# A change to a kernel

A Trainium2 kernel in raw Bass. Each change is traced through the code before it is run; then its result is given, and at the end why.

## The inputs

From the reference program:

~~~python
kernel_name = 'mk_rec_standalone_d1_rec_r8_6bdfae'
_drawn_inputs = setup_inputs
def setup_inputs(seed: int=0):
    np.random.seed(seed)
    _w = jnp.asarray
    def _rec_inputs():
        import jax
        import jax.numpy as jnp
        _rk = jax.random.key(seed)
        r_M = -0.00340659 + 1.00146 * jax.random.normal(jax.random.fold_in(_rk, 1), (512, 512), jnp.float32)
        r_mask = jax.random.bernoulli(jax.random.fold_in(_rk, 2), 0.8999, (1, 512, 6250))
        return (r_M, r_mask)
    r_M, r_mask = _rec_inputs()
    def _L0_rec_setup():
        import jax, jax.numpy as jnp
        import numpy as np
        HEADS = 8
        DIM_HEADS = 64
        LN_EPS = 1e-05
        def layer_norm(x):
            mu = jnp.mean(x, axis=-1, keepdims=True)
            var = jnp.var(x, axis=-1, keepdims=True)
            return (x - mu) / jnp.sqrt(var + LN_EPS)
        key = jax.random.key(seed)
        ks = jax.random.split(key, 12)
        e, n, M_dim, d = (256, 6250, 512, 256)
        inner = HEADS * DIM_HEADS
        s = lambda fan: 1.0 / np.sqrt(fan)
        return {'M': jax.random.normal(ks[0], (e, M_dim), jnp.float32), 'x': jax.random.normal(ks[1], (n, d), jnp.float32), 'mask': jax.random.bernoulli(ks[2], 0.9, (1, e, n)), 'Wq': jax.random.normal(ks[3], (inner, M_dim), jnp.float32) * s(M_dim), 'Wkv': jax.random.normal(ks[4], (2 * inner, d), jnp.float32) * s(d), 'bkv': jax.random.normal(ks[5], (2 * inner,), jnp.float32) * 0.01, 'Wo': jax.random.normal(ks[6], (M_dim, inner), jnp.float32) * s(inner), 'bo': jax.random.normal(ks[7], (M_dim,), jnp.float32) * 0.01, 'W1': jax.random.normal(ks[8], (4 * M_dim, M_dim), jnp.float32) * s(M_dim), 'b1': jax.random.normal(ks[9], (4 * M_dim,), jnp.float32) * 0.01, 'W2': jax.random.normal(ks[10], (M_dim, 4 * M_dim), jnp.float32) * s(4 * M_dim), 'b2': jax.random.normal(ks[11], (M_dim,), jnp.float32) * 0.01}
    _L0_rec_all = _L0_rec_setup()
    _L0_rec_in = {k: v for k, v in _L0_rec_all.items() if k in ('x', 'Wq', 'Wkv', 'bkv', 'Wo', 'bo', 'W1', 'b1', 'W2', 'b2')}
    del _L0_rec_all
    return {'r_M': r_M, 'r_mask': r_mask, 'L0_rec_x': _L0_rec_in['x'], 'L0_rec_Wq': _L0_rec_in['Wq'], 'L0_rec_Wkv': _L0_rec_in['Wkv'], 'L0_rec_bkv': _L0_rec_in['bkv'], 'L0_rec_Wo': _L0_rec_in['Wo'], 'L0_rec_bo': _L0_rec_in['bo'], 'L0_rec_W1': _L0_rec_in['W1'], 'L0_rec_b1': _L0_rec_in['b1'], 'L0_rec_W2': _L0_rec_in['W2'], 'L0_rec_b2': _L0_rec_in['b2']}
def setup_inputs(seed=0):
    import zlib
    import numpy as np
    out = dict(_drawn_inputs(seed))
    spreads = {}
    factors = {'L0_rec_bkv': 5.271, 'L0_rec_bo': 5.614, 'L0_rec_b1': 8.0, 'L0_rec_b2': 6.723}
    for name, (base, spread) in spreads.items():
        noise = np.random.default_rng([zlib.crc32(name.encode()), seed]).standard_normal(out[name].shape)
        drawn = base * np.exp(spread * noise) if base else spread * noise
        out[name] = jnp.asarray(drawn.astype(out[name].dtype))
    for name, factor in factors.items():
        out[name] = (out[name] * factor).astype(out[name].dtype)
    return out
~~~

## The kernel

This version passes the check below. Parts that the changes do not touch are left out, as marked.

~~~python
from contextlib import ExitStack
import concourse.bass as bass
from concourse import mybir
from concourse.alu_op_type import AluOpType as ALU
ACT = mybir.ActivationFunctionType
F32 = mybir.dt.float32
F32R = mybir.dt.float32r
BF16 = mybir.dt.bfloat16
U8 = mybir.dt.uint8
P = 128
E = 512
N = 6250
D = 256
DM = 512
INNER = 512
HEADS = 8
DH = 64
FF = 2048
QT = E // P
PAIRS = HEADS // 2
U = 2 * QT
KT = 7
CHUNK = KT * P
CHUNKS = -(-N // CHUNK)
NPAD = CHUNKS * CHUNK
HALF = CHUNK // 2
TV = 2 * KT
FT = FF // P
DC = D // P
MC = DM // P
KEYS_AT = 3
BIG = 2.0 ** 100
EPS = 1e-5
HALVES = [(half, to) for half in range(2) for to in range(2)]
SCALE = DH ** -0.5
TERMS = ((0, 0), (0, 1), (1, 0))
V_SLOTS = -(-KT // 2)
PRE = 2
ACT_COPIES = (0, 1, 2, 4, 6, 8, 10, 12)
TP_USES = (TV + 1) // 3
BODY = PAIRS * U + V_SLOTS + PAIRS
def chunk_schedule(first, last):
    out = []
    def products(p, start, keys, ahead):
        done = start
        parts = [[] for _ in range(KT)]
        for n, k in enumerate(keys):
            parts[KEYS_AT + n].extend([("K", k, 0), ("H", k, 0)])
            parts[KEYS_AT + n + 1].append(("H", k, 1))
            parts[KEYS_AT + n + (1 if n + 1 < len(keys) else 2)].extend([("L", k, 0), ("L", k, 1)])
        while ahead < 2:
            out.append(("T", p, ahead))
            ahead += 1
        if p + 1 < PAIRS:
            out.append(("E", p + 1, start - 1))
        for k in range(KT):
            while ahead < min(TV, 2 * k + 4):
                out.append(("T", p, ahead))
                ahead += 1
            if p + 1 == PAIRS and last and k % 2 == 0 and k // 2 < p:
                out.extend([("G", k // 2, 0), ("B", k // 2, 0), ("D", k // 2, 0)])
            if k == 1:
                out.append(("Z", p, 0))
                if p == 0 and not last:
                    out.append(("X", 0, 0))
                if p > 0 and last:
                    out.append(("O", 0, p - 1))
            if p + 1 < PAIRS and done < U:
                for n in range(2):
                    if done < U:
                        out.extend([("S", p + 1, done)])
                        if done > start:
                            out.append(("E", p + 1, done - 1))
                        done += 1
                    if k == 0 and n == 0:
                        out.extend([("W", p, 0), ("W", p, 1)])
            elif p + 1 < PAIRS and k == KEYS_AT:
                out.append(("E", p + 1, U - 1))
            out.extend(parts[k])
            if ("W", p, 2 * k) not in out:
                out.extend([("W", p, 2 * k), ("W", p, 2 * k + 1)])
    def output(p):
        return [] if first and p < 0 else [("F", p, 0), ("A", p, 0)] + ([("N", p, 0)] if last and p >= 0 else [])
    for p in range(PAIRS):
        keys = (2, 3) if p == 0 else () if p == 1 or last else (PAIRS + p - 2,)
        copy = [] if first and p <= 1 else [("C", p - 2, 0)]
        if p == 1 and not first:
            out.extend([*copy, ("V", 0, 0), ("S", 1, 0), ("T", 0, 0),
                        ("V", 0, 1), *output(-1), ("S", 1, 1), ("E", 1, 0), ("T", 0, 1),
                        ("V", 0, 2), ("S", 1, 2), ("T", 0, 2), ("V", 0, 3), ("E", 1, 1), ("S", 1, 3), ("E", 1, 2)])
            products(0, 4, keys, 3)
            continue
        if first and p == 0:
            for i in range(U):
                out.extend([("S", 0, i)] + ([("V", 0, i // 2)] if i % 2 == 0 else []) + ([("E", 0, i - 1)] if i else []))
                if i in (1, 3):
                    k = keys[i // 2]
                    out.extend([("K", k, 0), ("H", k, 0), ("H", k, 1)])
                if i in (3, 7):
                    k = keys[i // 4]
                    out.extend([("L", k, 0), ("L", k, 1)])
            out.append(("E", 0, U - 1))
            continue
        out.extend([("S", p, 0), *copy, *output(p - 2), ("S", p, 1)])
        if first and p == 1:
            out.extend([("T", 0, 0), ("T", 0, 1), ("E", 1, 0)])
            products(0, 2, keys, 2)
        else:
            out.extend([("T", p - 1, 0), ("T", p - 1, 1), ("E", p, 0)])
            products(p - 1, 2, keys, 2)
    if last:
        tail = PAIRS - 1
        out.extend([("C", tail - 1, 0), *output(tail - 1)])
        products(tail, U, (), 0)
        out.extend([("C", tail, 0), ("Y", 0, 0), *output(tail), ("Y", 0, 1), ("G", tail, 0), ("B", tail, 0), ("D", tail, 0),
                    ("Y", 0, 2), ("R", 0, 0), ("R", 0, 1), ("R", 0, 2), ("Y", 0, 3), ("R", 0, 3)])
    return out
def build(nc, x, mask, mt, mn, wq, wk, wv, bk, bv, wo, bo, w1, b1, w2, b2, out):
    with ExitStack() as ctx:
        def sb(name, shape, dt, where=ctx):
            return where.enter_context(nc.sbuf_tensor(name, shape, dt))
        def psum(name, shape):
            return ctx.enter_context(nc.psum_tensor(name, shape, F32))
        def sem(name):
            return ctx.enter_context(nc.semaphore(name))
        slot = psum("slot", [P, 2, 2, 512])
        tail = psum("tail", [P, 4, 512])
        tp = tail[:, :3]
        outT = tail[:, 3]
        ident = sb("ident", [P, P], F32)
        q2 = [sb("q2_hi", [P, HEADS, E], F32R), sb("q2_lo", [P, HEADS, E], F32R)]
        acc = sb("acc", [P, PAIRS, QT, P], F32)
# ... lines 133 to 159 left out
        pre = att.enter_context(ExitStack())
        mt_raw = sb("mt_raw", [P, MC, E], F32, pre)
        wq_raw = sb("wq_raw", [P, MC, INNER], F32, pre)
        mt2 = [sb("mt_hi", [P, MC, E], F32R, pre), sb("mt_lo", [P, MC, E], F32R, pre)]
        wq2 = [sb("wq_hi", [P, MC, INNER], F32R, pre), sb("wq_lo", [P, MC, INNER], F32R, pre)]
        wk_raw = sb("wk_raw", [P, DC, INNER], F32, pre)
        wv_raw = sb("wv_raw", [P, DC, INNER], F32, pre)
# ... lines 167 to 170 left out
        m_res = sb("m_res", [P, QT, DM], F32)
        w1_raw = sb("w1_raw", [P, 2, MC, P], F32)
        w2_raw = sb("w2_raw", [P, 2, DM], F32)
        ao2 = [sb("ao_hi", [P, PAIRS, E], F32R), sb("ao_lo", [P, PAIRS, E], F32R)]
        w12 = [sb("w1_hi", [P, 2, MC, P], F32R), sb("w1_lo", [P, 2, MC, P], F32R)]
        w22 = [sb("w2_hi", [P, 2, DM], F32R), sb("w2_lo", [P, 2, DM], F32R)]
        norm = sb("norm", [P, QT, DM], F32)
        stats = sb("stats", [P, QT, 6], F32)
        meanvar = sb("meanvar", [P, QT, 2], F32)
        var_eps = sb("var_eps", [P, QT], F32)
        rstd = sb("rstd", [P, QT], F32)
        shift = sb("shift", [P, QT], F32)
        mT2 = [sb("mT_hi", [P, MC, E], F32R), sb("mT_lo", [P, MC, E], F32R)]
        hid = sb("hid", [P, 2, E], F32)
        hid2 = [sb("hid_hi", [P, 2, E], F32R), sb("hid_lo", [P, 2, E], F32R)]
# ... lines 186 to 212 left out
        proj_done, m_ready, ln_step, mres2 = sem("proj_done"), sem("m_ready"), sem("ln_step"), sem("mres2")
        mT_filled, mThi, mTlo = sem("mT_filled"), sem("mThi_s"), sem("mTlo_s")
        w1hi, w1lo, w2hi, w2lo = sem("w1hi_s"), sem("w1lo_s"), sem("w2hi_s"), sem("w2lo_s")
        hid_filled, hidhi, hid_f32, hidlo = sem("hid_filled"), sem("hidhi_s"), sem("hid_f32"), sem("hidlo_s")
        shift_ready, var_kept = sem("shift_ready"), sem("var_kept")
        var_ready, rstd_ready = sem("var_ready"), sem("rstd_ready")
        down_done, z_ready = sem("down_done"), sem("z_ready")
        def in_register(eng, value):
            return value if isinstance(value, int) else eng.to_reg(value)
        def rows(half):
            return slice(DH * half, DH * half + DH)
        def x_taken(c):
            return c + 2
        def q_bank(p):
            return tail[:, p]
        def early(c, p):
            return isinstance(c, int) and c == 0 and 2 <= p < PAIRS
        def key_banks(c, p, j):
            return tail[:, 2 * p - PAIRS:2 * p - PAIRS + 2, :HALF] if early(c, p) else slot[:, j, :, :HALF]
        def slot_use(c, i):
            g = PRE + i if isinstance(c, int) and c == 0 else i
            return g % 2, c * (BODY // 2) + g // 2
        def slot_plan(c, sched):
            plan, i = {}, 0
            for step in sched:
                if step[0] in "SV" or step[0] == "K" and not early(c, step[1]):
                    plan[step] = i
                    i += 1
            return plan
        def pair_no(c, p):
            return c * PAIRS + p
        def tp_use(n, i):
            return i % 3, n * TP_USES + i // 3
        def chunks(eng, body):
            body(0, chunk_schedule(True, False))
            mid = chunk_schedule(False, False)
            with eng.Fori(1, CHUNKS - 1) as c:
                body(c, mid)
            body(CHUNKS - 1, chunk_schedule(False, True))
        def hidden_tiles(eng, body):
            for j in range(2):
                body(0, j)
            with eng.Fori(2, FT - 3, 2) as i:
                for j in range(2):
                    body(i, j)
            for j in range(2):
                body(FT - 2, j)
        def per_head(stat, p):
            v = stat[:, p, :].rearrange("p (h t) -> p t h", h=2)
            return v.unsqueeze(3).to_broadcast([P, QT, 2, DH])
        def head(p, h):
            start = P * (p % PAIRS) + DH * h
            return slice(start, start + DH)
        def by_tile(bank):
            return bank.rearrange("p (k n) -> p k n", k=MC)
        def gather_bank(p):
            return tp[:, 0] if p == PAIRS - 1 else slot[:, p // 2, p % 2]
        def by_head(t):
            return t.rearrange("p t (h d) -> p t h d", h=2)
        block = ctx.enter_context(nc.Block())
        @block.sync
        def _(sp):
            sp.dma_start(wk_raw[:], wk).then_inc(wk_in, 16)
            for b in range(2):
                cols = slice(b * HALF, b * HALF + HALF)
                sp.dma_start(x_raw[:, :, cols], x[0, :, :, cols]).then_inc(x0_in[b], 16)
            for i in range(2):
                part = slice(i * MC // 2, (i + 1) * MC // 2)
                sp.dma_start(mt_raw[:, part], mt[:, part]).then_inc(mt_in[i], 16)
                sp.dma_start(wq_raw[:, part], wq[:, part]).then_inc(wq_in[i], 16)
            sp.dma_start(bk_sb[:], bk).then_inc(bk_in, 16)
            sp.dma_start(mask_raw[:], mask[0]).then_inc(mask_in, 16)
            sp.dma_start(wv_raw[:], wv).then_inc(wv_in, 16)
            sp.dma_start(bv_sb[:], bv).then_inc(bias_in, 16)
            sp.dma_start(b1_sb[:], b1).then_inc(bias_in, 16)
            sp.dma_start(bo_sb[:], bo.to_broadcast([P, DM])).then_inc(bias_in, 16)
            sp.dma_start(b2_sb[:], b2.to_broadcast([P, DM])).then_inc(bias_in, 16)
            for p in range(PAIRS):
                for part, done in enumerate((qhi_done, qlo_done)):
                    sp.wait_ge(done, p + 1)
                    for half in range(2):
                        sp.dma_start(q2[part][rows(1 - half), 2 * p + half].bitcast(F32),
                                     q2[part][rows(half), 2 * p + half].bitcast(F32)).then_inc(q_placed[p], 16)
            with sp.Fori(1, CHUNKS) as c:
                taken, lowered = in_register(sp, x_taken(c - 1)), in_register(sp, c * QT)
# ... lines 298 to 302 left out
                sp.dma_start(mask_raw[:], mask[bass.ds(c, 1)].rearrange("a p k n -> (a p) k n")).then_inc(mask_in, 16)
            j, before = slot_use(CHUNKS - 1, slot_plan(CHUNKS - 1, chunk_schedule(False, True))[("V", 0, V_SLOTS - 1)])
            sp.wait_ge(filled[j], before + 1)
            sp.wait_ge(lower_ready, CHUNKS * QT)
# ... lines 307 to 317 left out
            for t in range(QT):
                sp.wait_ge(z_ready, t + 1)
                sp.dma_start(out[t], norm[:, t]).then_inc(out_done, 16)
            sp.wait_ge(out_done, 16 * QT)
        @block.gpsimd
        def _(pool):
            nc.gpsimd.memset(ident[:], 0.0).then_inc(zeroed, 1)
            nc.gpsimd.memset(total[:], 0.0)
            nc.gpsimd.memset(minus_half[:], -0.5)
            nc.gpsimd.memset(acc[:], 0.0)
            nc.gpsimd.memset(negmax_old[:], 3e38).then_inc(zeroed, 1)
            pool.wait_ge(zeroed, 2)
            nc.gpsimd.affine_select(out=ident[:], in_=ident[:], compare_op=ALU.not_equal, fill=1.0, base=0,
                                    pattern=[[-1, P]], channel_multiplier=1).then_inc(ident_ready, 1)
            def lower_tile(t):
                nc.gpsimd.tensor_scalar(lower[:, t], mask_raw[:, t], -1.0, -BIG, ALU.add, ALU.mult).then_inc(lower_ready, 1)
# ... lines 334 to 340 left out
            def body(c, sched):
                plan = slot_plan(c, sched)
                if isinstance(c, int) and c == CHUNKS - 1:
                    pool.wait_ge(lower_ready, CHUNKS * QT)
                    nc.gpsimd.memset(lower[:, :, N - c * CHUNK:], 2 * BIG).then_inc(lower_ready, 1)
                for step in sched:
                    kind, p, i = step
                    if kind == "Z":
# ... lines 349 to 358 left out
                        nc.gpsimd.tensor_tensor(total[:, p], total[:, p], psumrow[:, p], ALU.add).then_inc(stats_kept, 1)
                        if not isinstance(n, int) or n >= PAIRS:
                            pool.wait_ge(tp_copied[2], (n - PAIRS + 1) * TP_USES + 1)
                        nc.gpsimd.tensor_tensor(by_head(acc[:, p]), by_head(acc[:, p]), per_head(alpha, p), ALU.mult).then_inc(acc_scaled, 1)
# ... lines 363 to 390 left out
            def hidden_lo(i, j):
                pool.wait_ge(hidhi, i + j + 1)
                nc.gpsimd.tensor_tensor(hid2[1][:, j], hid[:, j], hid2[0][:, j], ALU.subtract).then_inc(hidlo, 1)
            def inv_deviation(t, before):
                pool.wait_ge(var_ready, before + t + 1)
                nc.gpsimd.tensor_scalar(var_eps[:, t:t + 1], meanvar[:, t, 1:2], EPS, None, ALU.add).then_inc(var_kept, 1)
                pool.wait_ge(var_kept, before + t + 1)
                nc.gpsimd.tensor_tensor(rstd[:, t:t + 1], var_eps[:, t:t + 1], minus_half[:], ALU.pow).then_inc(rstd_ready, 1)
                pool.wait_ge(rstd_ready, before + t + 1)
                nc.gpsimd.tensor_scalar(shift[:, t:t + 1], meanvar[:, t, 0:1], rstd[:, t:t + 1], -1.0, ALU.mult, ALU.mult).then_inc(shift_ready, 1)
            for t in range(QT):
                inv_deviation(t, 0)
            for t in range(QT):
                pool.wait_ge(m_ready, t + 1)
                nc.gpsimd.tensor_tensor(m_res[:, t], norm[:, t], b2_sb[:], ALU.add).then_inc(mres2, 1)
            hidden_tiles(pool, hidden_lo)
            for t in range(QT):
                inv_deviation(t, QT)
        @block.scalar
        def _(act):
            def keys_hi(p, banks, half):
                nc.scalar.activation(kst[rows(half), 2 * p + half].rearrange("p (b n) -> p b n", b=2),
                                     banks[rows(half)], ACT.Identity, bias=bk_sb[rows(half), p:p + 1]).then_inc(khi_done, 1)
            act.wait_ge(wk_in, 16)
            nc.scalar.copy(wk2[0][:], wk_raw[:]).then_inc(wk_hi, 1)
            for b in range(2):
                cols = slice(b * HALF, b * HALF + HALF)
                act.wait_ge(x0_in[b], 16)
                nc.scalar.copy(x2[0][:, :, cols], x_raw[:, :, cols]).then_inc(xhi_ready, 1)
            for i in range(2):
                part = slice(i * MC // 2, (i + 1) * MC // 2)
                act.wait_ge(mt_in[i], 16)
                nc.scalar.copy(mt2[0][:, part], mt_raw[:, part]).then_inc(mt_hi, 1)
                act.wait_ge(wq_in[i], 16)
                nc.scalar.copy(wq2[0][:, part], wq_raw[:, part]).then_inc(wq_hi, 1)
            act.wait_ge(bk_in, 16)
            for p in range(2):
# ... lines 428 to 430 left out
            for p in range(PAIRS):
# ... lines 432 to 435 left out
                if p == 0:
                    act.wait_ge(wv_in, 16)
                    nc.scalar.copy(wv2[0][:], wv_raw[:]).then_inc(wv_hi, 1)
            def body(c, sched):
                plan = slot_plan(c, sched)
                for step in sched:
# ... lines 442 to 448 left out
                    if kind == "V":
                        j, before = slot_use(c, plan[step])
                        n = min(2, KT - 2 * i)
                        act.wait_ge(filled[j], before + 1)
                        nc.scalar.copy(val[:, 2 * i:2 * i + n], slot[:, j, :n]).then_inc(drained[j], 1)
                    if kind == "H":
                        j = None
# ... lines 456 to 461 left out
                        keys_hi(p % PAIRS, key_banks(c, p, j), i)
                    if kind == "T" and i in ACT_COPIES:
                        n = pair_no(c, p) * TV + i
                        b, before = tp_use(pair_no(c, p), i)
                        act.wait_ge(tp_filled[b], before + 1)
                        if not isinstance(n, int) or n >= 4:
                            act.wait_ge(pv_done, n - 3)
                        nc.scalar.copy(pT[:, (p * TV + i) % 4], tp[:, b]).then_inc(tp_copied[b], 1)
                    if kind == "C":
                        n = pair_no(c, p)
                        act.wait_ge(pv_done, (n + 1) * TV)
                        if not isinstance(n, int) or n >= 1:
                            act.wait_ge(tp_filled[2], n * TP_USES)
                        nc.scalar.copy(outT_sb[:], outT[:]).then_inc(outT_copied, 1)
                    if kind == "B":
                        act.wait_ge(aoT_filled, p + 1)
                        nc.scalar.activation(ao2[0][:, p], gather_bank(p), ACT.Identity, bias=bv_sb[:, p:p + 1]).then_inc(aohi, 1)
                    if kind == "Z":
                        act.wait_ge(drop_ready, pair_no(c, p) + 1)
                        nc.scalar.activation(alpha[:, p % PAIRS], drop[:, p % PAIRS], ACT.Exp).then_inc(alpha_ready, 1)
            chunks(act, body)
            def up_weights_hi(n, j):
                act.wait_ge(w1_in[j], (n - j) * 8 + 16)
                nc.scalar.copy(w12[0][:, j], w1_raw[:, j]).then_inc(w1hi, 1)
            def down_weights_hi(n, j):
                act.wait_ge(w2_in[j], (n - j) * 8 + 16)
                nc.scalar.copy(w22[0][:, j], w2_raw[:, j]).then_inc(w2hi, 1)
            def layer_scale(t, before, done):
                act.wait_ge(shift_ready, before + t + 1)
                nc.scalar.activation(norm[:, t], norm[:, t], ACT.Identity, scale=rstd[:, t:t + 1], bias=shift[:, t:t + 1]).then_inc(done, 1)
            up_weights_hi(0, 0)
            up_weights_hi(1, 1)
            down_weights_hi(0, 0)
            def transposed_hi(t):
                act.wait_ge(mT_filled, t + 1)
                nc.scalar.copy(mT2[0][:, :, P * t:P * t + P], by_tile(tp[:, t % 2])).then_inc(mThi, 1)
            for t in range(QT):
                layer_scale(t, 0, m_ready)
                if t >= 1:
                    transposed_hi(t - 1)
            transposed_hi(QT - 1)
            def hidden_f32(i, j):
                n = i + j
                act.wait_ge(hid_filled, n + 1)
                if not isinstance(n, int) or n >= 2:
                    act.wait_ge(hidlo, n - 1)
                nc.scalar.activation(hid[:, j], tp[:, j], ACT.Relu, bias=b1_sb[:, bass.ds(n, 1)]).then_inc(hid_f32, 1)
                if not isinstance(n, int) or n + 2 < FT:
                    up_weights_hi(n + 2, j)
                if not isinstance(n, int) or n + 1 < FT:
                    if not isinstance(n, int) or n > 0:
                        act.wait_ge(down_done, n)
                    down_weights_hi(n + 1, 1 - j)
            hidden_tiles(act, hidden_f32)
            for t in range(QT):
                layer_scale(t, QT, z_ready)
        @block.vector
        def _(dve):
            def keys_lo(p, banks, half, done):
                lo = nc.vector.scalar_tensor_tensor(
                    out=kst[rows(1 - half), 2 * p + half].rearrange("p (b n) -> p b n", b=2),
                    in0=banks[rows(half)], scalar=bk_sb[rows(half), p:p + 1],
                    in1=kst[rows(half), 2 * p + half].rearrange("p (b n) -> p b n", b=2), op0=ALU.add, op1=ALU.subtract)
                if half == 1:
                    lo.then_inc(done, 1)
            dve.wait_ge(wk_hi, 1)
            nc.vector.tensor_tensor(wk2[1][:], wk_raw[:], wk2[0][:], ALU.subtract).then_inc(wk_lo, 1)
            for b in range(2):
                cols = slice(b * HALF, b * HALF + HALF)
                dve.wait_ge(xhi_ready, b + 1)
                nc.vector.tensor_tensor(x2[1][:, :, cols], x_raw[:, :, cols], x2[0][:, :, cols], ALU.subtract).then_inc(xlo_ready, 1)
            for i in range(2):
                part = slice(i * MC // 2, (i + 1) * MC // 2)
                dve.wait_ge(mt_hi, i + 1)
                nc.vector.tensor_tensor(mt2[1][:, part], mt_raw[:, part], mt2[0][:, part], ALU.subtract).then_inc(mt_lo, 1)
                dve.wait_ge(wq_hi, i + 1)
                nc.vector.tensor_tensor(wq2[1][:, part], wq_raw[:, part], wq2[0][:, part], ALU.subtract).then_inc(wq_lo, 1)
            dve.wait_ge(bk_in, 16)
            for p in range(2):
# ... lines 541 to 543 left out
            for p in range(PAIRS):
                dve.wait_ge(qhi_done, p + 1)
                for half in range(2):
                    last = nc.vector.scalar_tensor_tensor(out=q2[1][rows(half), 2 * p + half], in0=q_bank(p)[rows(half)],
                                                          scalar=-SCALE, in1=q2[0][rows(half), 2 * p + half],
                                                          op0=ALU.mult, op1=ALU.subtract)
                last.then_inc(qlo_done, 1)
            dve.wait_ge(zeroed, 2)
            def body(c, sched):
                plan = slot_plan(c, sched)
                for step in sched:
                    kind, p, i = step
                    if kind == "S":
                        j, before = slot_use(c, plan[step])
                        t = i % QT
                        final = isinstance(c, int) and c == CHUNKS - 1
                        written = in_register(dve, before + 1)
                        masks = taken = None
                        if p == 0 and (i == 0 if final else i < QT):
                            masks = in_register(dve, CHUNKS * QT + 1 if final else c * QT + t + 1)
                        if i == 0 and (not isinstance(c, int) or c > 0):
                            taken = in_register(dve, 2 * (pair_no(c, p) - PAIRS + 1))
                        dve.wait_ge(zeroed, 2)
# ... lines 567 to 570 left out
                        dve.wait_ge(filled[j], written)
                        nc.vector.tensor_tensor_reduce(
                            out=prob[:, p % 2, i].rearrange("p (b n) -> p b n", b=2),
                            in0=slot[:, j, :, :HALF], in1=lower[:, t].rearrange("p (b n) -> p b n", b=2),
                            scale=1.0, scalar=negmax_old[:, p, i:i + 1], op0=ALU.add, op1=ALU.min,
                            accum_out=negmax[:, p, i:i + 1]).then_inc(drained[j], 1)
                    if kind == "L":
                        j = None if early(c, p) else slot_use(c, plan[("K", p, 0)])[0]
                        dve.wait_ge(khi_done, 2 * (c * PAIRS + p) + 2)
                        keys_lo(p % PAIRS, key_banks(c, p, j), i, early_placed if early(c, p) else drained[j])
                    if kind == "T" and i not in ACT_COPIES:
                        n = pair_no(c, p) * TV + i
                        b, before = tp_use(pair_no(c, p), i)
                        dve.wait_ge(tp_filled[b], before + 1)
                        if not isinstance(n, int) or n >= 4:
                            dve.wait_ge(pv_done, n - 3)
                        nc.vector.tensor_copy(pT[:, (p * TV + i) % 4], tp[:, b]).then_inc(tp_copied[b], 1)
                    if kind == "A":
                        n = pair_no(c, p)
# ... lines 590 to 592 left out
                        own = acc[:, p % PAIRS].rearrange("p t n -> p (t n)")
                        nc.vector.tensor_tensor(own, own, tp[:, b], ALU.add).then_inc(tp_copied[b], 1)
                    if kind == "N":
                        n = pair_no(c, p)
                        b, before = tp_use(n, TV)
                        dve.wait_ge(stats_kept, 2 * (n + 1))
                        nc.vector.reciprocal(inv[:, p], total[:, p]).then_inc(inv_ready, 1)
                        dve.wait_ge(tp_copied[b], before + 1)
                        dve.wait_ge(inv_ready, p + 1)
                        nc.vector.tensor_tensor(by_head(acc[:, p]), by_head(acc[:, p]), per_head(inv, p), ALU.mult).then_inc(norm_ready, 1)
                    if kind == "D":
                        dve.wait_ge(aohi, p + 1)
                        nc.vector.scalar_tensor_tensor(out=ao2[1][:, p], in0=gather_bank(p), scalar=bv_sb[:, p:p + 1], in1=ao2[0][:, p],
                                                       op0=ALU.add, op1=ALU.subtract).then_inc(aolo, 1)
            chunks(dve, body)
            def layer_norm(t, src, count):
                nc.vector.tensor_tensor(norm[:, t], src, m_res[:, t], ALU.add).then_inc(ln_step, 1)
                dve.wait_ge(ln_step, count + 1)
                nc.vector.bn_stats(stats[:, t], norm[:, t]).then_inc(ln_step, 1)
                dve.wait_ge(ln_step, count + 2)
                nc.vector.bn_aggr(meanvar[:, t], stats[:, t]).then_inc(var_ready, 1)
            def up_weights_lo(n, j):
                dve.wait_ge(w1hi, n + 1)
                nc.vector.tensor_tensor(w12[1][:, j], w1_raw[:, j], w12[0][:, j], ALU.subtract).then_inc(w1lo, 1)
            def down_weights_lo(n, j):
                dve.wait_ge(w2hi, n + 1)
                nc.vector.tensor_tensor(w22[1][:, j], w2_raw[:, j], w22[0][:, j], ALU.subtract).then_inc(w2lo, 1)
            up_weights_lo(0, 0)
            up_weights_lo(1, 1)
            down_weights_lo(0, 0)
            def transposed_lo(t):
                dve.wait_ge(mThi, t + 1)
                nc.vector.tensor_tensor(mT2[1][:, :, P * t:P * t + P], by_tile(tp[:, t % 2]), mT2[0][:, :, P * t:P * t + P],
                                        ALU.subtract).then_inc(mTlo, 1)
            dve.wait_ge(mres_ready, 1)
            for t in range(QT):
                dve.wait_ge(proj_done, t + 1)
                layer_norm(t, slot[:, t // 2, t % 2], 2 * t)
                if t >= 2:
                    transposed_lo(t - 2)
            for t in range(QT - 2, QT):
                transposed_lo(t)
            def hidden_hi(i, j):
                n = i + j
                dve.wait_ge(hid_f32, n + 1)
                nc.vector.tensor_copy(hid2[0][:, j], hid[:, j]).then_inc(hidhi, 1)
                if not isinstance(n, int) or n + 2 < FT:
                    up_weights_lo(n + 2, j)
                if not isinstance(n, int) or n + 1 < FT:
                    down_weights_lo(n + 1, 1 - j)
            hidden_tiles(dve, hidden_hi)
            dve.wait_ge(mres2, QT)
            for t in range(QT):
                dve.wait_ge(down_done, FT + t)
                layer_norm(t, slot[:, t // 2, t % 2], 2 * (QT + t))
        @block.tensor
        def _(pe):
            def products(dst, stationary, moving, terms):
                for n, (a, b, k) in enumerate(terms):
                    last = nc.tensor.matmul(dst, stationary(a, k), moving(b, k), start=(n == 0), stop=(n == len(terms) - 1))
                return last
            def split(width):
                return [(a, b, k) for a, b in TERMS for k in range(width)]
            def keys_half(p, banks, b):
                return products(banks[:, b], lambda a, k: wk2[a][:, k, P * p:P * p + P],
                                lambda m, k: x2[m][:, k, b * HALF:b * HALF + HALF], split(DC))
            pe.wait_ge(wk_hi, 1)
            pe.wait_ge(wk_lo, 1)
            for b in range(2):
                pe.wait_ge(xhi_ready, b + 1)
                pe.wait_ge(xlo_ready, b + 1)
# ... lines 664 to 672 left out
            for p in range(PAIRS):
                products(q_bank(p), lambda a, k: wq2[a][:, k, P * p:P * p + P],
                         lambda b, k: mt2[b][:, k], split(MC)).then_inc(q_filled, 1)
            pe.wait_ge(wv_hi, 1)
            pe.wait_ge(wv_lo, 1)
            pe.wait_ge(ident_ready, 1)
            def project(t, start, end):
                terms = [(a, b, k) for k in range(start, end) for a, b in TERMS]
                for n, (a, b, k) in enumerate(terms):
                    last = nc.tensor.matmul(slot[:, t // 2, t % 2], ao2[a][:, k, P * t:P * t + P], wo2[b][:, k],
                                            start=(start == 0 and n == 0), stop=(end == PAIRS and n == len(terms) - 1))
                return last
            def body(c, sched):
                plan = slot_plan(c, sched)
                for step in sched:
# ... lines 688 to 692 left out
                    if kind == "S":
                        h, t = 2 * p + i // QT, i % QT
                        if isinstance(c, int) and c == 0 and i == 0:
                            pe.wait_ge(q_placed[p], 16 * 4)
                        for part in range(2):
                            for b in range(2):
                                last = nc.tensor.matmul(slot[:, j, b, :HALF], q2[part][:, h, P * t:P * t + P],
                                                        kst[:, h, b * HALF:b * HALF + HALF], start=(part == 0), stop=(part == 1))
                        last.then_inc(filled[j], 1)
                    if kind == "V":
                        for n in range(min(2, KT - 2 * i)):
                            kt = 2 * i + n
                            last = products(slot[:, j, n], lambda a, k: x2[a][:, k, P * kt:P * kt + P],
                                            lambda m, k: wv2[m][:, k], split(DC))
                        last.then_inc(filled[j], 1)
                    if kind == "K":
# ... lines 709 to 716 left out
                    if kind == "T":
                        kt, h = i // 2, i % 2
                        if i == 0 and isinstance(c, int) and c == 0 and p == 0:
                            pe.wait_ge(early_placed, 2)
                        if kt == 0:
                            pe.wait_ge(exp_done, pair_no(c, p) * U + QT * (h + 1))
                        b, before = tp_use(pair_no(c, p), i)
                        if not isinstance(before, int) or before > 0:
                            pe.wait_ge(tp_copied[b], before)
                        for t in range(QT):
                            last = nc.tensor.transpose(tp[:, b, P * t:P * t + P],
                                                       prob[:, p % 2, QT * h + t, P * kt:P * kt + P], ident[:])
                        last.then_inc(tp_filled[b], 1)
                    if kind == "W":
                        kt, h = i // 2, i % 2
                        if i == 0:
                            if p == 0:
                                for v in (V_SLOTS - 2, V_SLOTS - 1):
                                    vj, v_before = slot_use(c, plan[("V", 0, v)])
                                    pe.wait_ge(drained[vj], v_before + 1)
                            if not isinstance(c, int) or pair_no(c, p) > 0:
                                pe.wait_ge(outT_copied, pair_no(c, p))
                        b, before = tp_use(pair_no(c, p), i)
                        pe.wait_ge(tp_copied[b], before + 1)
                        nc.tensor.matmul(outT[DH * h:DH * h + DH], val[:, kt, head(p, h)],
                                         pT[:, (p * TV + i) % 4], start=(kt == 0), stop=(kt == KT - 1)).then_inc(pv_done, 1)
                    if kind == "F":
                        n = pair_no(c, p)
                        b, before = tp_use(n, TV)
                        pe.wait_ge(outT_copied, n + 1)
                        pe.wait_ge(tp_copied[b], before)
                        for t in range(QT):
                            last = nc.tensor.transpose(tp[:, b, P * t:P * t + P], outT_sb[:, P * t:P * t + P], ident[:])
                        last.then_inc(tp_filled[b], 1)
                    if kind == "G":
                        pe.wait_ge(norm_ready, p + 1)
                        if p == 0:
                            for unit in (U - 2, U - 1):
                                gj, g_before = slot_use(c, plan[("S", PAIRS - 1, unit)])
                                pe.wait_ge(drained[gj], g_before + 1)
                        for t in range(QT):
                            last = nc.tensor.transpose(gather_bank(p)[:, P * t:P * t + P], acc[:, p, t], ident[:])
                        last.then_inc(aoT_filled, 1)
                    if kind == "Y":
                        if i == 0:
                            pe.wait_ge(wohi, 1)
                            pe.wait_ge(wolo, 1)
                            pe.wait_ge(aolo, PAIRS - 1)
                        project(i, 0, PAIRS - 1)
                    if kind == "R":
                        pe.wait_ge(aolo, PAIRS)
                        project(i, PAIRS - 1, PAIRS).then_inc(proj_done, 1)
            chunks(pe, body)
            for t in range(QT):
                pe.wait_ge(m_ready, t + 1)
                if t >= 2:
                    pe.wait_ge(mTlo, t - 1)
                for k in range(MC):
                    last = nc.tensor.transpose(tp[:, t % 2, P * k:P * k + P], norm[:, t, P * k:P * k + P], ident[:])
                last.then_inc(mT_filled, 1)
            def up(n, j):
                pe.wait_ge(w1lo, n + 1)
                if not isinstance(n, int) or n >= 2:
                    pe.wait_ge(hid_f32, n - 1)
                products(tp[:, j], lambda a, k: w12[a][:, j, k], lambda b, k: mT2[b][:, k], split(MC)).then_inc(hid_filled, 1)
            def down(n, j, first, last_one):
                pe.wait_ge(w2lo, n + 1)
                pe.wait_ge(hidlo, n + 1)
                for t in range(QT):
                    for i, (a, b) in enumerate(TERMS):
                        last = nc.tensor.matmul(slot[:, t // 2, t % 2], hid2[a][:, j, P * t:P * t + P], w22[b][:, j],
                                                start=first and i == 0, stop=last_one and i == len(TERMS) - 1)
                    if last_one or t == QT - 1:
                        last.then_inc(down_done, 1)
            pe.wait_ge(mTlo, QT)
            up(0, 0)
            up(1, 1)
            down(0, 0, True, False)
            with pe.Fori(2, FT - 1, 2) as i:
                up(i, 0)
                down(i - 1, 1, False, False)
                up(i + 1, 1)
                down(i, 0, False, False)
            down(FT - 1, 1, False, True)
def layouts(a):
    import numpy as np
    x = np.zeros((NPAD, D), np.float32)
    x[:N] = a["L0_rec_x"]
    mask = np.zeros((E, NPAD), bool)
    mask[:, :N] = a["r_mask"].reshape(E, N)
    m = a["r_M"]
    wkv = a["L0_rec_Wkv"]
    bkv = a["L0_rec_bkv"]
    def rows(w, k):
        return w.T.reshape(k, P, -1).transpose(1, 0, 2)
    return {
        "x": x.reshape(CHUNKS, CHUNK, DC, P).transpose(0, 3, 2, 1),
        "mask": mask.reshape(QT, P, CHUNKS, CHUNK).transpose(2, 1, 0, 3),
        "mt": rows(m, MC),
        "mn": m.reshape(QT, P, DM).transpose(1, 0, 2),
        "wq": rows(a["L0_rec_Wq"], MC),
        "wk": rows(wkv[:INNER], DC),
        "wv": rows(wkv[INNER:], DC),
        "bk": bkv[:INNER].reshape(PAIRS, P).T,
        "bv": bkv[INNER:].reshape(PAIRS, P).T,
        "wo": rows(a["L0_rec_Wo"], PAIRS),
        "bo": a["L0_rec_bo"].reshape(1, DM),
        "w1": a["L0_rec_W1"].reshape(FT, P, MC, P).transpose(0, 3, 2, 1),
        "b1": a["L0_rec_b1"].reshape(FT, P).T,
        "w2": a["L0_rec_W2"].T.reshape(FT, P, DM),
        "b2": a["L0_rec_b2"].reshape(1, DM),
    }
def kernel(**inputs):
    import numpy as np
    import concourse.bacc as bacc
    from concourse.bass_utils import run_bass_kernel_spmd
    arrays = {f"in_{k}": np.ascontiguousarray(v) for k, v in layouts({k: np.asarray(v) for k, v in inputs.items()}).items()}
    nc = bacc.Bacc("TRN2", target_bir_lowering=False, num_devices=1)
    aps = {k[3:]: nc.dram_tensor(k, v.shape, mybir.dt.from_np(v.dtype), kind="ExternalInput").ap() for k, v in arrays.items()}
    out = nc.dram_tensor("out_z", (QT, P, DM), F32, kind="ExternalOutput").ap()
    build(nc, **aps, out=out)
    r = run_bass_kernel_spmd(nc, [arrays], core_ids=[0])
    return r.results[0]["out_z"].reshape(E, DM)
~~~

## The check

Each version is built for the chip and then run in the instruction-level simulator with its race detector on. The run must end, and the outputs must be finite and agree with the reference within bounds. A version can fail by a data race, a semaphore race, a deadlock, NaN or inf, wrong values, a read of memory that it has not written, or a refusal by the build. The simulator fills memory that was never written with NaN and refuses most reads of bytes that still belong to an earlier tile. The race detector takes semaphore waits and drains, with what follows from them, as order. Queue order serves between TensorE's matmuls and transposes, except in the row-tile case below; on another engine it does not order a compute instruction's write after an earlier compute instruction's read, whatever the distance. It also counts as data races, when nothing orders them, two engines on one PSUM bank and 32-partition quadrant, reads included; two matmuls from different row tiles of one tiling mode into one bank and quadrant; and two Pool instructions in which different Q7 cores both read or both write the same 16 partitions, the cores being counted from each operand's start partition. A wait on an engine's compute instruction covers its earlier compute instructions. Most reads of SBUF or PSUM bytes last written under another tensor's name are refused, padding included.

## Change 1, to the kernel above

~~~diff
--- before.py
+++ after.py
@@ -96,7 +96,7 @@
                 if i in (1, 3):
                     k = keys[i // 2]
                     out.extend([("K", k, 0), ("H", k, 0), ("H", k, 1)])
-                if i in (3, 7):
+                if i in (3, 5):
                     k = keys[i // 4]
                     out.extend([("L", k, 0), ("L", k, 1)])
             out.append(("E", 0, U - 1))
@@ -263,8 +263,8 @@
         def head(p, h):
             start = P * (p % PAIRS) + DH * h
             return slice(start, start + DH)
-        def by_tile(bank):
-            return bank.rearrange("p (k n) -> p k n", k=MC)
+        def m_bank(t):
+            return tail[:, 1 + t % 3].rearrange("p (k n) -> p k n", k=MC)
         def gather_bank(p):
             return tp[:, 0] if p == PAIRS - 1 else slot[:, p // 2, p % 2]
         def by_head(t):
@@ -494,7 +494,7 @@
             down_weights_hi(0, 0)
             def transposed_hi(t):
                 act.wait_ge(mT_filled, t + 1)
-                nc.scalar.copy(mT2[0][:, :, P * t:P * t + P], by_tile(tp[:, t % 2])).then_inc(mThi, 1)
+                nc.scalar.copy(mT2[0][:, :, P * t:P * t + P], m_bank(t)).then_inc(mThi, 1)
             for t in range(QT):
                 layer_scale(t, 0, m_ready)
                 if t >= 1:
@@ -622,15 +622,13 @@
             down_weights_lo(0, 0)
             def transposed_lo(t):
                 dve.wait_ge(mThi, t + 1)
-                nc.vector.tensor_tensor(mT2[1][:, :, P * t:P * t + P], by_tile(tp[:, t % 2]), mT2[0][:, :, P * t:P * t + P],
+                nc.vector.tensor_tensor(mT2[1][:, :, P * t:P * t + P], m_bank(t), mT2[0][:, :, P * t:P * t + P],
                                         ALU.subtract).then_inc(mTlo, 1)
             dve.wait_ge(mres_ready, 1)
             for t in range(QT):
                 dve.wait_ge(proj_done, t + 1)
                 layer_norm(t, slot[:, t // 2, t % 2], 2 * t)
-                if t >= 2:
-                    transposed_lo(t - 2)
-            for t in range(QT - 2, QT):
+            for t in range(QT):
                 transposed_lo(t)
             def hidden_hi(i, j):
                 n = i + j
@@ -769,16 +767,28 @@
             chunks(pe, body)
             for t in range(QT):
                 pe.wait_ge(m_ready, t + 1)
-                if t >= 2:
-                    pe.wait_ge(mTlo, t - 1)
+                if t >= 3:
+                    pe.wait_ge(mTlo, t - 2)
                 for k in range(MC):
-                    last = nc.tensor.transpose(tp[:, t % 2, P * k:P * k + P], norm[:, t, P * k:P * k + P], ident[:])
+                    last = nc.tensor.transpose(m_bank(t)[:, k], norm[:, t, P * k:P * k + P], ident[:])
                 last.then_inc(mT_filled, 1)
             def up(n, j):
                 pe.wait_ge(w1lo, n + 1)
                 if not isinstance(n, int) or n >= 2:
                     pe.wait_ge(hid_f32, n - 1)
-                products(tp[:, j], lambda a, k: w12[a][:, j, k], lambda b, k: mT2[b][:, k], split(MC)).then_inc(hid_filled, 1)
+                terms = split(MC)
+                if isinstance(n, int) and n == 0:
+                    terms.sort(key=lambda term: term[1])
+                    done = sum(term[1] == 0 for term in terms)
+                    pe.wait_ge(mThi, QT)
+                    for i, (a, b, k) in enumerate(terms[:done]):
+                        nc.tensor.matmul(tp[:, j], w12[a][:, j, k], mT2[b][:, k], start=(i == 0), stop=False)
+                    pe.wait_ge(mTlo, QT)
+                    for i, (a, b, k) in enumerate(terms[done:]):
+                        last = nc.tensor.matmul(tp[:, j], w12[a][:, j, k], mT2[b][:, k], start=False, stop=(i == MC - 1))
+                    last.then_inc(hid_filled, 1)
+                    return
+                products(tp[:, j], lambda a, k: w12[a][:, j, k], lambda b, k: mT2[b][:, k], terms).then_inc(hid_filled, 1)
             def down(n, j, first, last_one):
                 pe.wait_ge(w2lo, n + 1)
                 pe.wait_ge(hidlo, n + 1)
@@ -788,7 +798,6 @@
                                                 start=first and i == 0, stop=last_one and i == len(TERMS) - 1)
                     if last_one or t == QT - 1:
                         last.then_inc(down_done, 1)
-            pe.wait_ge(mTlo, QT)
             up(0, 0)
             up(1, 1)
             down(0, 0, True, False)
~~~

### Trace

1. The diff, hunk by hunk.
 - `chunk_schedule`, first chunk: the second `L` pair moves from after unit 7 to after unit 5.
 - `by_tile` goes. `m_bank(t)` is new: PSUM `tail[:, 1 + t % 3]`, viewed as [P, 4, 128].
 - ACT `transposed_hi` reads `m_bank(t)`.
 - DVE `transposed_lo` reads `m_bank(t)`, and all four calls come after the four `layer_norm` calls.
 - PE: transposes write `m_bank(t)[:, k]`; the reuse wait becomes `t >= 3`, `mTlo >= t - 2`.
 - PE `up(0, 0)`: terms sorted by `b`, eight issued after `mThi >= QT`, four after `mTlo >= QT`.
 - The `mTlo >= QT` wait before `up(0, 0)` goes.

2. Schedule move. `keys = (2, 3)`. At i=3, `keys[3 // 4]` is 2; at i=5, `keys[5 // 4]` is `keys[1]` = 3. The L steps are still one pair for each key. K and H of pair 3 are emitted at i=3 (`keys[i // 2]` = keys[1]), before L at i=5. DVE waits `khi_done >= 2 * (0 + 3) + 2` = 8. Pairs 0 and 1 account for 4, pair 2 brings 6, pair 3 brings 8, so both ACT halves of pair 3 are finished.

3. Can the move make a cycle, or upset slot numbers? Pair 3 is `early`, so its K is not in `slot_plan`, and `keys_lo` increments `early_placed`, not `drained`; no slot number changes. DVE now waits for H(3) before S6. H(3) stands at i=3 in ACT's order, behind E(0,2), which follows DVE's S2. Nothing that H(3) stands behind in the printed order comes after S5, so no cycle forms. The `K`, `E` and `H` waits are partly left out, but their steps do not move.

4. Early keys banks. Pair 3 uses `tail[:, 2:4]`. L(2) reads tail 0 and 1 while ACT may be on tail 2 and 3: separate banks. PE's T(0,0) still waits `early_placed >= 2`, both L halves of both pairs. The L output rows in `kst` are heads 6 and 7, while S(0,6) and S(0,7) read head `2 * 0 + 6 // 4` = 1. There is no overlap.

5. Bank map of the new transposes: t=0 tail 1, t=1 tail 2, t=2 tail 3, t=3 tail 1. `m_bank(t)[:, k]` is 128 fp32 columns, 512 B at byte 512k of a 2 KiB bank, the same place as `P * k:P * k + P`. Four transposes fill one bank. ACT and DVE read [P, 4, 128] against the `mT2` slice [P, 4, 128]; shapes agree.

6. Tail 3 was `outT`. Is its last reader finished before the t=2 transposes? The last pair's W writes it, then ACT's `C` copies it with `outT_copied`, and PE's `F` waits `outT_copied >= n + 1`. The `R` steps and the transposes come later on PE. That access is ordered.

7. Tail 1 and 2. The last T copies of pair 3 are covered by W's `tp_copied` waits. `A` of pair 3 uses `tp_use(n, 14)`: 14 % 3 = 2, tail 2, read by DVE. DVE's `D` for pair 3 comes after it in the queue, and PE waits `aolo >= PAIRS` in `R`. A wait on an engine's compute instruction covers its earlier compute instructions, so tail 2 is free too. Tail 0 was `gather_bank(3)`: ACT's `B` precedes `D` through `aohi`, and D is covered by `aolo >= 4`.

8. Reuse of tail 1 at t=3. PE waits `mTlo >= 3 - 2` = 1, i.e. `transposed_lo(0)` done, which itself waited `mThi >= 1`, so ACT's read is done also. The dropped t=2 wait guarded a bank that t=2 no longer shares with t=0: tail 3 against tail 1.

9. Bank collisions in this stretch. The Trainium skill on PSUM says two engines on one bank and quadrant at once is an error, reads included. ACT reads bank t after `mT_filled >= t + 1`; DVE reads it after `mThi >= t + 1`. ACT on t=3 (tail 1) starts after PE's t=3 fill, which followed DVE's t=0 read. DVE reading tail 2 while ACT reads tail 3 or tail 1 is a different bank.

10. Deadlock from delaying the DVE work? PE at t=3 waits `m_ready >= 4` and `mTlo >= 1`. DVE reaches `transposed_lo(0)` after `layer_norm(3)`, needing `proj_done >= 4`, all issued before the PE transpose loop. ACT runs scale 0, scale 1, hi 0, scale 2, hi 1, scale 3, hi 2, hi 3. Scale 3 needs Pool's `shift_ready >= 4`, from DVE's fourth `var_ready`; hi 1 needs only PE's t=1 fill. None needs `mTlo`. The chain completes.

11. DVE neighbours. The layer norms now run together. `ln_step` counts stay 2t: trip 0 waits 1, 2; trip 3 waits 7, 8. `norm`, `stats`, `meanvar` are indexed by t, so no trip overwrites another's bytes. The moved calls took away only `mThi` waits, and nothing in `layer_norm` reads `mT2` or `tail`.

12. `up(0, 0)` terms. `split(4)` gives 12: (0,0), (0,1), (1,0), each k 0..3. A stable sort by `term[1]` gives (0,0)x4, (1,0)x4, then (0,1)x4; `done` = 8. `start` only on the first, `stop` at i=3 of the second loop. All 12 products are kept, with one `hid_filled` increment. The first eight read `mT2[0]` only, covered by `mThi >= 4`. `w12[0]` and `w12[1]` are covered by `w1lo >= 1`, whose DVE instruction waited `w1hi`.

13. Does `up(0, 0)` hit a bank DVE is still reading? It writes `tp[:, 0]` = tail 0; `transposed_lo` reads tail 1, 2, 3, 1. The banks are disjoint, and that is what shifting by one achieves. No other start flag falls in tail 0 between the two halves of the group, so its written-bits survive.

14. Removed wait. `up(1, 1)` writes tail 1, last read by `transposed_lo(3)`, and reads `mT2[1]`. PE has by then passed `mTlo >= QT` inside `up(0, 0)`, as it has for `down(0, ...)` writing `slot`, which `layer_norm` read before. In the Fori, n is not an int, so `up(i, 0)` takes the `products` path; `up(15, 1)` is its last trip. The local `i` in `up` does not touch the loop's variable.

15. `by_tile` has no printed use left; the omitted lines cannot be checked.

16. Weighing. No fault was followed to the end. The riskiest new access is the first half of `up(0, 0)` running beside DVE's reads of the transposes; it closes with `tail[:, 1 + t % 3]` against `tp[:, 0]`, and `pe.wait_ge(mTlo, QT)` closes the rest. The reuse of the `outT` bank closes with `pe.wait_ge(outT_copied, n + 1)`. A pass is forecast.

Verdict before the run: it passes the check (chance of passing: 94 in 100).

### Result

The version passed the check.

## Why change 1 passed

A near version failed with a data race:

~~~text
PsumBankConflict: PSUM bank conflict (core 0): PE WRITE(tail) and the earlier DVE READ(tail) both use PSUM bank 4, partitions 0-31, and nothing orders them: the earlier instruction is DVE instruction #746 and engine PE is only synchronized with DVE instructions through #743.
Prior Instruction I-2305 : DVE TensorTensor wait:S[mThi_s]>=4 out=[dt.float32r@mT_lo_set+384:[[2048, 128], [512, 4], [1, 128]]] in=[dt.float32@tail_set:[[2048, 128], [1, 512]], dt.float32r@mT_hi_set+384:[[2048, 128], [512, 4], [1, 128]]] op=AluOpType.subtract  update:S[mTlo_s]++1
[cut]
~~~

From that version to this one:

~~~diff
--- before.py
+++ after.py
@@ -264,6 +264,6 @@
             start = P * (p % PAIRS) + DH * h
             return slice(start, start + DH)
-        def by_tile(bank):
-            return bank.rearrange("p (k n) -> p k n", k=MC)
+        def m_bank(t):
+            return tail[:, 1 + t % 3].rearrange("p (k n) -> p k n", k=MC)
         def gather_bank(p):
             return tp[:, 0] if p == PAIRS - 1 else slot[:, p // 2, p % 2]
@@ -495,5 +495,5 @@
             def transposed_hi(t):
                 act.wait_ge(mT_filled, t + 1)
-                nc.scalar.copy(mT2[0][:, :, P * t:P * t + P], by_tile(tp[:, t % 3])).then_inc(mThi, 1)
+                nc.scalar.copy(mT2[0][:, :, P * t:P * t + P], m_bank(t)).then_inc(mThi, 1)
             for t in range(QT):
                 layer_scale(t, 0, m_ready)
@@ -623,5 +623,5 @@
             def transposed_lo(t):
                 dve.wait_ge(mThi, t + 1)
-                nc.vector.tensor_tensor(mT2[1][:, :, P * t:P * t + P], by_tile(tp[:, t % 3]), mT2[0][:, :, P * t:P * t + P],
+                nc.vector.tensor_tensor(mT2[1][:, :, P * t:P * t + P], m_bank(t), mT2[0][:, :, P * t:P * t + P],
                                         ALU.subtract).then_inc(mTlo, 1)
             dve.wait_ge(mres_ready, 1)
@@ -771,5 +771,5 @@
                     pe.wait_ge(mTlo, t - 2)
                 for k in range(MC):
-                    last = nc.tensor.transpose(tp[:, t % 3, P * k:P * k + P], norm[:, t, P * k:P * k + P], ident[:])
+                    last = nc.tensor.transpose(m_bank(t)[:, k], norm[:, t, P * k:P * k + P], ident[:])
                 last.then_inc(mT_filled, 1)
             def up(n, j):
~~~

The first eight matmuls of `up(0, 0)` start after `pe.wait_ge(mThi, QT)`, when DVE may still be in `transposed_lo`. They write `tp[:, 0]`, which is tail bank 0. The version holds because `m_bank(t)` returns `tail[:, 1 + t % 3]`: t = 0, 1, 2, 3 use tail 1, 2, 3, 1, so DVE never reads tail 0 there. Everything later on PE, `up(1, 1)` into tail 1 included, follows `pe.wait_ge(mTlo, QT)`.

The near version used `tp[:, t % 3]`, giving tail 0, 1, 2, 0. Its message names the DVE subtract with `wait:S[mThi_s]>=4`, which is t = 3, reading the first bank of `tail` (PSUM bank 4, after the four of `slot`). PE was ordered only through DVE #743. With four consecutive `transposed_lo` calls ending at #746, #743 is t = 0, which the `mTlo >= t - 2` wait at t = 3 covers. The cut message does not print the PE instruction; it is likely the first matmul of `up(0, 0)`.

The deciding rule is the Trainium skill's PSUM page: two different engines on one bank and 32-partition quadrant need a semaphore between them. The kernel before the change waited `mTlo >= QT` ahead of `up(0, 0)`, so its use of tail 0 for transposes was safe.

On a chip. No chip run of this version is shown, and a pass in the simulator leaves that open.

The trace in hindsight. The forecast was right. Step 13 decided it: `up(0, 0)` writes tail 0 while `transposed_lo` reads tail 1, 2, 3, 1, "and that is what shifting by one achieves". The near version's message bears this out. Step 14 closed the removed wait for `up(1, 1)` and `down`, step 8 the reuse of tail 1, and step 6 the former `outT` bank. Step 10's "None needs `mTlo`" holds only for direct waits: ACT's hi 3 waits `mT_filled >= 4`, and PE's t = 3 fill waits `mTlo >= 1`. That wait needs only hi 0 and the four layer norms, so the chain still completes. Steps 2 and 3 rested partly on left-out `K`, `E` and `H` waits; the pass settles in the simulator that the earlier `L` pair makes no cycle. It also settles step 15's doubt: no left-out line that ran needed `by_tile`.

To carry over. When a wait for a second reader is moved into the middle of a matmul group so that its first products start early, check that the group's destination PSUM bank differs from every bank that reader may still be reading, the wrapped-around index included.
